# A change to a kernel

A Trainium2 kernel in raw Bass. Each change is traced through the code before it is run; then its result is given, and at the end why.

## The inputs

From the reference program:

~~~python
kernel_name = 'mk_decoder_postln_d4_seqx_r8_6d6d22'
~~~

The reference program's inputs, by name, type and shape:

~~~text
x: float32 [4, 512, 128]
ctx_1024: float32 [4, 154, 128]
mask_BxS2_if1: int32 [4, 154]
mask_BxSxS2_ik0: int32 [4, 512, 154]
mask_BxS2_bk0: bool [4, 154]
L0_attn_Wq: float32 [128, 128]
L0_attn_Wk: float32 [128, 128]
L0_attn_Wv: float32 [128, 128]
L0_xattn_w_q: float32 [128, 128]
L0_xattn_w_k: float32 [128, 128]
L0_xattn_w_v: float32 [128, 128]
L0_xattn_w_o: float32 [128, 128]
L0_ffn_gate_weight: float32 [16, 128]
L0_ffn_e_bias: float32 [16]
L0_ffn_gate_proj: float32 [16, 64, 128]
L0_ffn_up_proj: float32 [16, 64, 128]
L0_ffn_down_proj: float32 [16, 128, 64]
L1_attn_q_proj_weight: float32 [128, 128]
L1_attn_k_proj_weight: float32 [128, 128]
L1_attn_v_proj_weight: float32 [128, 128]
L1_attn_o_proj_weight: float32 [128, 128]
L1_xattn_Wq: float32 [128, 128]
L1_xattn_Wkv: float32 [16, 128]
L1_xattn_Wc: float32 [128, 128]
L1_ffn_ln_g: float32 [128]
L1_ffn_ln_b: float32 [128]
L1_ffn_attn_w: float32 [128, 128]
L1_ffn_attn_b: float32 [128]
L1_ffn_gate_w: float32 [128, 8]
L1_ffn_w1: float32 [8, 128, 512]
L1_ffn_b1: float32 [8, 512]
L1_ffn_w2: float32 [8, 512, 128]
L1_ffn_b2: float32 [8, 128]
L1_ffn_next_w: float32 [128, 128]
L1_ffn_next_b: float32 [128]
L2_attn_wq1: float32 [16, 128, 8]
L2_attn_wk1: float32 [16, 128, 8]
L2_attn_wq2: float32 [16, 128, 8]
L2_attn_wk2: float32 [16, 128, 8]
L2_attn_wv: float32 [16, 128, 8]
L2_attn_ln_gamma: float32 [128]
L2_attn_ln_beta: float32 [128]
L2_attn_lamb: float32 []
L2_xattn_W_kv: float32 [128, 256]
L2_xattn_b_kv: float32 [256]
L2_xattn_W_q: float32 [128, 128]
L2_xattn_b_q: float32 [128]
L2_xattn_W_o: float32 [128, 128]
L2_xattn_b_o: float32 [128]
L2_ffn_gate_w: float32 [128, 64]
L2_ffn_shared_gate_w: float32 [128, 1]
L2_ffn_shared_gate_up_w: float32 [128, 512]
L2_ffn_shared_down_w: float32 [256, 128]
L2_ffn_expert_gate_up_w: float32 [64, 128, 128]
L2_ffn_expert_down_w: float32 [64, 64, 128]
L3_attn_Wqkv: float32 [384, 128]
L3_attn_bqkv: float32 [384]
L3_attn_Wproj: float32 [128, 128]
L3_attn_bproj: float32 [128]
L3_attn_scale: float32 []
L3_xattn_ln_x_g: float32 [128]
L3_xattn_ln_x_b: float32 [128]
L3_xattn_ln_l_g: float32 [128]
L3_xattn_ln_l_b: float32 [128]
L3_xattn_q_gamma: float32 [64]
L3_xattn_k_gamma: float32 [64]
L3_xattn_W_q: float32 [128, 128]
L3_xattn_W_kv: float32 [128, 256]
L3_xattn_W_out: float32 [128, 128]
L3_xattn_b_out: float32 [128]
L3_ffn_Wqkv: float32 [6, 128, 3072]
L3_ffn_q_scale: float32 [6, 64]
L3_ffn_k_scale: float32 [6, 64]
L3_ffn_Wo: float32 [6, 1024, 128]
L3_ffn_ln_g: float32 [6, 128]
L3_ffn_ln_b: float32 [6, 128]
L3_ffn_W1: float32 [6, 128, 682]
L3_ffn_b1: float32 [6, 682]
L3_ffn_W2: float32 [6, 341, 128]
L3_ffn_b2: float32 [6, 128]
~~~

## The kernel

This version passes the check below. Parts that the changes do not touch are left out, as marked.

~~~python
from contextlib import ExitStack
import concourse.bass as bass
from concourse import mybir
F32 = mybir.dt.float32
BF16 = mybir.dt.bfloat16
I32 = mybir.dt.int32
U32 = mybir.dt.uint32
ALU = mybir.AluOpType
ACT = mybir.ActivationFunctionType
AX = mybir.AxisListType
P = 128
B, S, D = 4, 512, 128
CTX = 154
T = B * S
QT = S // P
NT = T // P
WINDOW = 32
# ... lines 18 to 32 left out
    def sbuf(name, shape, dtype=F32):
        _USED[name] = n = _USED.get(name, 0) + 1
        return stack.enter_context(nc.sbuf_tensor(f"{name}_{n}", shape, dtype))
# ... lines 36 to 52 left out
    def __init__(self, engine, sem, before=0):
        self.engine, self.sem, self.before, self.n = engine, sem, before, 0
# ... lines 55 to 62 left out
    sbuf = room(nc, stack)
# ... lines 64 to 71 left out
    g.ones = sbuf("ones_row", [1, S])
# ... lines 73 to 86 left out
def load_chip(nc, g, io):
    with ExitStack() as stack:
        s = signals(nc, stack, "loaded", "cast_done", "filled", "cleared", "patterns_done", "columns_ready",
                    "columns_stored")
        with nc.Block() as block:
            @block.tensor
            def _(pe):
                pe.wait_ge(g.cast_loaded, 112)
                pe.wait_ge(s["filled"], 1)
# ... lines 96 to 115 left out
            def _(dve):
                nc.vector.memset(g.ones_bf[:, :], 1.0).then_inc(s["filled"], 1)
                nc.vector.memset(g.power[:, :], -0.5).then_inc(s["filled"], 1)
                nc.vector.memset(g.zero[:, :], 0.0).then_inc(s["filled"], 1)
                nc.vector.memset(g.ones[:, :], 1.0).then_inc(s["filled"], 1)
# ... lines 121 to 128 left out
            def _(act):
                act.wait_ge(s["filled"], 4)
                nc.scalar.activation(g.warm[:, :], g.zero[:, :], ACT.Exp).then_inc(s["filled"], 1)
# ... lines 132 to 135 left out
        sbuf = room(nc, stack)
# ... lines 137 to 266 left out
        sbuf = room(nc, stack)
# ... lines 268 to 354 left out
def attend(nc, g, q_parts, k_parts, rows, out, context, causal=False, key_bias=None, mask=None):
# ... lines 356 to 365 left out
    RING = 4
    QUAD = PAIRS // 2
    with ExitStack() as stack:
        sbuf = room(nc, stack)
# ... lines 370 to 383 left out
        fills = RING + 2 * RING + 2
        tile_rows = rows[:, :, :].rearrange("p (k h) d -> p k h d", h=H)
        q_bank, k_bank, x_bank = g.bank[0], g.bank[1], g.bank[2]
        d_bank, t_bank, o_bank = (g.bank[3], g.bank[4]), (g.bank[5], g.bank[6]), g.bank[7]
# ... lines 388 to 456 left out
        def pe_turned_masks(pe, n, b, k):
            k0 = ktiles[k][0]
            for e in range(2):
                pe.wait_ge(s["exp_done"], n * 2 * C + (2 * k + e + 3))
# ... lines 461 to 466 left out
        def pe_turned(pe, n, ring, k):
# ... lines 468 to 471 left out
            for e in range(2):
                rows_e = slice(64 * e, 64 * e + 64)
                if plain:
                    pe.wait_ge(s["exp_done"], n * 2 * C + (2 * k + e + 3))
                nc.tensor.matmul(t_bank[e][:, q0:S], k_stack[ring][rows_e, k0:k0 + P], q_stack[ring][rows_e, q0:S],
                                 start=plain, stop=True, skip_group_check=True).then_inc(s["turned_ready"], 1)
        def pe_values(pe, n, a, k):
# ... lines 479 to 482 left out
            pe.wait_ge(s["exp_done"], n * 2 * C + (2 * k + 6))
# ... lines 484 to 489 left out
            ins.then_inc(s["values_done"], 1)
# ... lines 491 to 496 left out
        def act_exp(act, n, a, k):
            k0, kn = ktiles[k]
            q0 = k0 if causal else 0
            for e in range(2):
                act.wait_ge(s["turned_ready"], n * 2 * C + (2 * k + e + 1))
                act.wait_ge(s["values_done"], n * C + (k + 2))
                nc.scalar.activation(probs[(a * C + k) % RING][e][0:kn, q0:S], t_bank[e][0:kn, q0:S], ACT.Exp,
                                     scale=scale).then_inc(s["exp_done"], 1)
# ... lines 505 to 515 left out
        def act_heads(act, n, a, quads):
            u = a % 2
            act.wait_ge(s["values_done"], n * C + (C + 5))
            act.wait_ge(s["heads_ready"], quads + 1)
            half = slice(64 * u, 64 * u + 64)
            nc.scalar.activation(headsT[half, :], o_bank[half, :], ACT.Copy).then_inc(s["headsT_copied"], 1)
# ... lines 522 to 559 left out
        with nc.Block() as block:
# ... lines 561 to 572 left out
            def _(pe):
# ... lines 574 to 599 left out
                pe.sem_inc(s["values_done"], 5)
                pe.sem_inc(s["heads_ready"], 1)
                pe.wait_ge(s["filled"], fills)
# ... lines 603 to 621 left out
            def _(act):
                def slot(n, b, a):
                    first = isinstance(n, int) and n == 0
# ... lines 625 to 640 left out
                act.sem_inc(s["exp_done"], 4)
# ... lines 642 to 649 left out
            def _(pool):
                pool.wait_ge(s["filled"], fills)
# ... lines 652 to 658 left out
            def _(dve):
# ... lines 660 to 671 left out
                for buffer in (*k_stack, *(buffer for couple in probs for buffer in couple)):
                    nc.vector.memset(buffer[:, :], 0.0).then_inc(s["filled"], 1)
                for buffer in pair_rows:
                    nc.vector.memset(buffer[:, :, :, :], 0.0).then_inc(s["filled"], 1)
                dve.wait_ge(s["filled"], fills)
# ... lines 677 to 686 left out
def load(nc, g, copies, ones=(), zeros=()):
    with ExitStack() as stack:
        s = signals(nc, stack, "loaded", "filled")
        with nc.Block() as block:
# ... lines 691 to 696 left out
            def _(dve):
                for buffers, value in ((ones, 1.0), (zeros, 0.0)):
                    for dst in buffers:
                        nc.vector.memset(dst, value).then_inc(s["filled"], 1)
# ... lines 701 to 703 left out
def context_attention_0(nc, g, io):
    with ExitStack() as stack:
        sbuf = room(nc, stack)
# ... lines 707 to 713 left out
        load(nc, g, [(w[n][:, :], io[f"L0_xattn_w_{n}"]) for n in w] +
             [(keep[:, :], io["mask_BxS2_if1"].rearrange("b s -> (b s)").unsqueeze(0))],
             ones=(rows[:, :, :],), zeros=(key_bias[:, :, :],))
# ... lines 717 to 730 left out
        sbuf = room(nc, stack)
# ... lines 732 to 741 left out
def remembered_attention_1(nc, g, io):
    with ExitStack() as stack:
        sbuf = room(nc, stack)
# ... lines 745 to 753 left out
        load(nc, g, [(w["q"][:, :], io["L1_xattn_Wq"]), (w["k"][:, :], io["L1_xattn_Wk16"]),
                     (w["v"][:, :], io["L1_xattn_Wv16"]), (w["o"][:, :], io["L1_xattn_Wc"]),
                     (iota[:, :], io["c_iota"])],
             ones=(rows[:, :, :], ones_column[:, :]), zeros=(key_bias[:, :, :], taken[:, :]))
# ... lines 758 to 774 left out
        sbuf = room(nc, stack)
# ... lines 776 to 832 left out
        sbuf = room(nc, stack)
# ... lines 834 to 848 left out
        sbuf = room(nc, stack)
# ... lines 850 to 895 left out
def context_attention_2(nc, g, io):
    with ExitStack() as stack:
        sbuf = room(nc, stack)
# ... lines 899 to 907 left out
        load(nc, g, [(w[n][:, :], io[f"L2_xattn_W_{n}"]) for n in w] +
# ... lines 909 to 911 left out
             ones=(rows[:, :, :],), zeros=(mask[1][:, :],))
# ... lines 913 to 925 left out
def spread_experts(nc, g, combine, n_experts, parts):
    with ExitStack() as stack:
        sbuf = room(nc, stack)
        split = sbuf("split", [P, 3, NT, n_experts], BF16)
# ... lines 930 to 1002 left out
def experts(nc, g, weights, n_pairs, n_experts, parts, select, yT):
    half = T // 2
    with ExitStack() as stack:
        sbuf = room(nc, stack)
# ... lines 1007 to 1012 left out
        s = signals(nc, stack, "filled", "w_loaded0", "w_loaded1", "w_used", "up_ready", "gated_done", "product_done",
# ... lines 1014 to 1016 left out
        with nc.Block() as block:
# ... lines 1018 to 1027 left out
            def _(pe):
                def up(h, a, m, u, blk):
                    n = m * 2 + blk
                    pe.wait_ge(s["hidden_done"], n + 1)
                    x = g.xT[:, ds(h * half + blk * S, S)]
# ... lines 1033 to 1035 left out
                    for j in range(3):
                        ins = nc.tensor.matmul(weight_bank[:, :], select[0:n_experts, ds(a * P, P)],
                                               parts[0:n_experts, j, ds(h * half + blk * S, S)],
                                               start=(j == 0), stop=(j == 2))
                    ins.then_inc(s["up_ready"], 1)
                def down(m, u, blk):
                    pe.wait_ge(s["hidden_done"], m * 2 + (blk + 3))
                    ins = nc.tensor.matmul(g.bank[blk][:, :], w[u][:, 2 * P:3 * P], hidden[blk][:, :],
                                           start=False, stop=True, skip_group_check=True)
# ... lines 1045 to 1047 left out
                pe.wait_ge(s["filled"], 1)
# ... lines 1049 to 1068 left out
            def _(act):
                act.sem_inc(s["y_stored"], 2)
                nc.scalar.activation(scrap[:, :], g.zero[:, :], ACT.Silu).then_inc(s["warmed"], 1)
                with act.Fori(0, 2) as h:
# ... lines 1073 to 1079 left out
                    for blk in range(2):
                        nc.scalar.activation(yT[:, ds(h * half + blk * S, S)], g.bank[blk][:, :],
# ... lines 1082 to 1085 left out
            def _(dve):
                nc.vector.memset(nothing[:, :], 0.0).then_inc(s["filled"], 1)
# ... lines 1088 to 1101 left out
def grouped_experts_0(nc, g, io):
    E, G, K = 16, 4, 4
    with ExitStack() as stack:
        sbuf = room(nc, stack)
# ... lines 1106 to 1108 left out
        with ExitStack() as inner:
# ... lines 1110 to 1116 left out
            total = sbuf("total", [P, NT])
# ... lines 1118 to 1121 left out
            s = signals(nc, inner, "exp_done", "routed")
            with nc.Block() as block:
                @block.scalar
                def _(act):
                    nc.scalar.activation(scores[:, :, :], logits[:, :, :], ACT.Exp, scale=-1.0).then_inc(s["exp_done"], 1)
                @block.vector
                def _(dve):
# ... lines 1129 to 1131 left out
                    dve.wait_ge(s["exp_done"], 1)
# ... lines 1133 to 1136 left out
                    first = True
                    for i in range(E // G):
                        for j in range(i + 1, E // G):
                            dst = best2 if first else pair
                            step(tt(dst[:, :, :], of[:, :, :, i], of[:, :, :, j], ALU.add))
                            if not first:
                                step(tt(best2[:, :, :], best2[:, :, :], pair[:, :, :], ALU.max))
                            first = False
# ... lines 1145 to 1155 left out
                    step(nc.vector.tensor_reduce(total[:, :], scores[:, :, :], AX.X, ALU.add))
                    step(ts(total[:, :], total[:, :], 1e-20, None, ALU.add))
                    step(nc.vector.reciprocal(total[:, :], total[:, :]))
                    step(tt(scores[:, :, :], scores[:, :, :], total[:, :].unsqueeze(2).to_broadcast([P, NT, E]), ALU.mult))
# ... lines 1160 to 1163 left out
def limited_experts_2(nc, g, io):
# ... lines 1165 to 1167 left out
    with ExitStack() as stack:
        sbuf = room(nc, stack)
# ... lines 1170 to 1172 left out
        with ExitStack() as inner:
# ... lines 1174 to 1177 left out
            most, total = sbuf("router_most", [P, NT]), sbuf("total", [P, NT])
# ... lines 1179 to 1184 left out
            load(nc, g, [(w[:, :], io["L2_ffn_router"]), (choose_f[:, :], io["c_select65"]),
                         (buf.goes_on[:, :, :], io["c_goes_on64"]), (before_f[:, :], io["c_before"])],
                 ones=(all_ones[:, :],))
            router_logits(nc, g, w, C, logits)
            s = signals(nc, inner, "shifted", "exp_done", "routed", "chosen_done", "counted")
            with nc.Block() as block:
                @block.scalar
                def _(act):
                    nc.scalar.activation(combine[:, :, E], logits[:, :, E], ACT.Exp, scale=-1.0).then_inc(s["exp_done"], 1)
                    act.wait_ge(s["shifted"], 2)
                    nc.scalar.activation(probs[:, :, :], logits[:, :, 0:E], ACT.Exp).then_inc(s["exp_done"], 1)
                @block.tensor
                def _(pe):
                    pe.wait_ge(s["chosen_done"], 1)
                    for t in range(NT):
                        dst = g.bank[t // 8][:, (t % 8) * E:(t % 8 + 1) * E]
                        nc.tensor.matmul(dst, before[:, :], chosen[:, t, :], start=True, stop=False,
                                         skip_group_check=True)
                        ins = nc.tensor.matmul(dst, all_ones[:, :], running[:, t, :], start=False, stop=True,
                                               skip_group_check=True)
                    ins.then_inc(s["counted"], 1)
                @block.vector
                def _(dve):
# ... lines 1208 to 1217 left out
                    dve.wait_ge(s["exp_done"], 2)
                    step(nc.vector.tensor_reduce(total[:, :], probs[:, :, :], AX.X, ALU.add))
                    step(nc.vector.reciprocal(total[:, :], total[:, :]))
                    step(tt(probs[:, :, :], probs[:, :, :], wide(total[:, :]), ALU.mult))
# ... lines 1222 to 1228 left out
                    step(nc.vector.tensor_reduce(total[:, :], probs[:, :, :], AX.X, ALU.add))
                    step(nc.vector.reciprocal(total[:, :], total[:, :]))
                    step(tt(probs[:, :, :], probs[:, :, :], wide(total[:, :]), ALU.mult))
# ... lines 1232 to 1246 left out
        sbuf = room(nc, stack)
# ... lines 1248 to 1400 left out
def linear_attention_3(nc, g, io):
    SMALL = 1e-3
    with ExitStack() as stack:
        sbuf = room(nc, stack)
# ... lines 1405 to 1414 left out
        ones = sbuf("ones", [P, S])
        load(nc, g, [(w[:, :], io["L3_attn_Wqkv"]), (w_o[:, :], io["L3_attn_Wproj"]),
                     (columns[:, :], io["L3_attn_columns"]), (same_head[:, :], io["c_same_head"])],
             ones=(ones[:, :],))
        s = signals(nc, stack, "qkv_ready", "lin_done", "low_done", "exp_done", "chain", "match_done", "denom_ready",
                    "y_done", "out_ready", "out_done")
        with nc.Block() as block:
# ... lines 1422 to 1435 left out
            def _(act):
                act.sem_inc(s["out_done"], 1)
                with act.Fori(0, B) as b:
                    for j in range(2):
                        act.wait_ge(s["low_done"], b * 2 + (j + 1))
                        nc.scalar.activation(low[j][:, :], low[j][:, :], ACT.Exp).then_inc(s["exp_done"], 1)
# ... lines 1442 to 1445 left out
            def _(dve):
                dve.sem_inc(s["lin_done"], 3)
                with dve.Fori(0, B) as b:
# ... lines 1449 to 1460 left out
                    dve.wait_ge(s["exp_done"], b * 2 + 2)
# ... lines 1462 to 1465 left out
                    step(nc.vector.tensor_tensor_scan(k_sum[:, :], ones[:, :], feat[1][:, :], 0.0, ALU.mult, ALU.add))
                    nc.vector.tensor_tensor(match[:, :], feat[0][:, :], k_sum[:, :], ALU.mult).then_inc(s["match_done"], 1)
                    step(nc.vector.tensor_tensor_scan(kv_sum[:, :], ones[:, :], kv[:, :], 0.0, ALU.mult, ALU.add))
# ... lines 1469 to 1476 left out
def sparse_or_soft_attention_0(nc, g, io):
    with ExitStack() as stack:
        sbuf = room(nc, stack)
# ... lines 1480 to 1483 left out
        with ExitStack() as inner:
            sbuf = room(nc, inner)
            absolute, all_ones = sbuf("absolute", [P, 1]), sbuf("all_ones", [P, P])
            s = signals(nc, inner, "summed", "total", "flagged")
            with nc.Block() as block:
                @block.vector
                def _(dve):
# ... lines 1491 to 1493 left out
                    dve.wait_ge(s["total"], 1)
# ... lines 1495 to 1498 left out
                def _(pe):
                    pe.wait_ge(s["summed"], 2)
                    nc.tensor.matmul(g.bank[0][:, 0:1], all_ones[:, :], absolute[:, :], start=True,
                                     stop=True).then_inc(s["total"], 1)
# ... lines 1503 to 1514 left out
def backwards(view, first, count):
    part = view[:, :, first:first + count]
# ... lines 1517 to 1520 left out
def sorted_attention(nc, g, w, flag, no_flag, y):
    steps = list(sorting_steps())
    with ExitStack() as stack:
        sbuf = room(nc, stack)
# ... lines 1525 to 1530 left out
        ones = sbuf("srt_ones", [P, S])
# ... lines 1532 to 1535 left out
        s = signals(nc, stack, "src_copied", "qk_ready", "qk_copied", "v_ready", "v_copied", "scores_ready",
                    "scores_copied", "chain", "max_done", "shifted", "soft_done", "scale_done", "soft_scaled",
                    "weights_done", "turned", "turned_copied", "y_ready", "y_copied", "filled")
        n_chain = 2 * len(steps) + 1 + QT + 5 + QT + 3
        with nc.Block() as block:
# ... lines 1541 to 1639 left out
            def _(dve):
                def sort(b, u, step, chain):
                    src_buf, dst = scores[u], buf_a
                    for size, mirrored in steps:
                        half = size // 2
                        a = src_buf[:, :, :].rearrange("p t (n m) -> p (t n) m", m=size)
                        o = dst[:, :, :].rearrange("p t (n m) -> p (t n) m", m=size)
                        low, high = a[:, :, 0:half], a[:, :, half:size]
                        if mirrored:
                            low_back, high_back = backwards(a, 0, half), backwards(a, half, half)
                        else:
                            low_back, high_back = low, high
                        nc.vector.tensor_tensor(o[:, :, 0:half], low, high_back, ALU.max).then_inc(s["chain"], 1)
                        nc.vector.tensor_tensor(o[:, :, half:size], low_back, high, ALU.min).then_inc(s["chain"], 1)
# ... lines 1654 to 1657 left out
                nc.vector.memset(ones[:, :], 1.0).then_inc(s["filled"], 1)
                dve.wait_ge(s["filled"], 1)
                dve.sem_inc(s["soft_scaled"], 1)
                dve.sem_inc(s["turned"], 1)
                with dve.Fori(0, B // 2) as i:
                    for u in range(2):
# ... lines 1664 to 1668 left out
                        first = buf_a[:, :, 0]
                        dve.wait_ge(s["soft_scaled"], b * QT + 1)
                        nc.vector.tensor_scalar(minus_max[:, :], first, -1.0, None, ALU.mult).then_inc(s["max_done"], 1)
                        step(nc.vector.tensor_tensor(buf_b[:, :, :], buf_a[:, :, :],
                                                     first.unsqueeze(2).to_broadcast([P, QT, S]), ALU.subtract))
                        dve.wait_ge(s["turned"], b * QT + 1)
                        for t in range(QT):
                            step(nc.vector.tensor_tensor_scan(buf_c[:, t, :], ones[:, :], buf_b[:, t, :], 0.0,
# ... lines 1677 to 1701 left out
def latent_attention_3(nc, g, io):
    HEADS, WIDE = 2, 64
    TILES = QT + 2
    ALL = TILES * P
    FLOOR = 1e8
    with ExitStack() as stack:
        sbuf = room(nc, stack)
# ... lines 1709 to 1711 left out
        v = [sbuf(f"lat_v{b}", [P, TILES, D]) for b in range(B)]
# ... lines 1713 to 1718 left out
def latent_projections(nc, g, io, qT, kT, v, bias_columns, bias_rows, w_out, b_out):
    HEADS, WIDE = 2, 64
    TILES = QT + 2
    ALL = TILES * P
    with ExitStack() as stack:
        sbuf = room(nc, stack)
# ... lines 1725 to 1730 left out
        mean_of = sbuf("lat_mean_of", [P, HEADS, WIDE])
        stats, moments = sbuf("lat_stats", [P, 2, TILES, 6]), sbuf("lat_moments", [P, 2, TILES, 2])
        shifted, rstd = sbuf("lat_shifted", [P, 2, TILES]), sbuf("lat_rstd", [P, 2, TILES])
        z = [sbuf(f"lat_z{u}", [P, TILES, D]) for u in range(2)]
# ... lines 1735 to 1742 left out
        with nc.Block() as block:
# ... lines 1744 to 1758 left out
            def _(pool):
                for b in range(B):
                    u = b % 2
                    pool.wait_ge(s["moments_done"], (b + 1) * TILES)
                    nc.gpsimd.tensor_scalar(shifted[:, u, :], moments[:, u, :, 1], EPS, None, ALU.add).then_inc(s["shift_done"], 1)
                    pool.wait_ge(s["shift_done"], b + 1)
                    if b >= 2:
                        pool.wait_ge(s["normal_done"], (b - 1) * TILES)
                    nc.gpsimd.tensor_tensor(rstd[:, u, :], shifted[:, u, :], g.power[:, 0:TILES], ALU.pow).then_inc(s["rstd_done"], 1)
            @block.tensor
            def _(pe):
                def turn(b):
                    pe.wait_ge(s["normal_done"], (b + 1) * TILES)
                    if b:
                        pe.wait_ge(s["zT_copied"], b * 2)
                    for t in range(TILES):
# ... lines 1775 to 1777 left out
                def products(b):
# ... lines 1779 to 1789 left out
                    for t in range(QT, TILES):
# ... lines 1791 to 1808 left out
                for b in range(B):
                    for i, n in enumerate((P, narrow)):
                        ins = nc.tensor.matmul(g.bank[7][0:n, b * 2 + i:b * 2 + i + 1],
                                               key_bias[0:1, b * CTX + i * P:b * CTX + i * P + n], g.ones[0:1, 0:1],
# ... lines 1813 to 1870 left out
            def _(dve):
                def source(b, t):
                    return g.x[:, b * QT + t, :] if t < QT else context[:, b, t - QT, :]
                def statistics(b):
                    u = b % 2
                    if b == 0:
                        for t in range(TILES):
# ... lines 1878 to 1880 left out
                    else:
                        for t in range(TILES):
                            nc.vector.bn_stats(stats[:, u, t, :], source(b, t)).then_inc(s["stats_done"], 1)
                    dve.wait_ge(s["stats_done"], (b + 1) * TILES)
                    if b >= 2:
                        dve.wait_ge(s["shift_done"], b - 1)
                    for t in range(TILES):
                        nc.vector.bn_aggr(moments[:, u, t, :], stats[:, u, t, :]).then_inc(s["moments_done"], 1)
                def normalise(b):
                    u = b % 2
                    dve.wait_ge(s["moments_done"], (b + 1) * TILES)
# ... lines 1892 to 1894 left out
                    for t in range(TILES):
# ... lines 1896 to 1915 left out
                for h in range(HEADS):
# ... lines 1917 to 1925 left out
                for h in range(HEADS):
                    nc.vector.tensor_scalar(bias_rows[h * WIDE:h * WIDE + 1, :, :], valid[:, :].rearrange("o (b k) -> o b k", b=B),
                                            0.0, MASKED, ALU.is_equal, ALU.mult).then_inc(s["bias_done"], 1)
                dve.wait_ge(s["turned_bias"], 1)
                nc.vector.tensor_copy(bias_columns[:, :, 0],
                                      g.bank[7][:, 0:2 * B].rearrange("p (b i) -> p b i", b=B)[:, :, 0]).then_inc(s["bias_done"], 1)
                nc.vector.tensor_copy(bias_columns[0:narrow, :, 1],
                                      g.bank[7][0:narrow, 0:2 * B].rearrange("p (b i) -> p b i", b=B)[:, :, 1]).then_inc(s["setup"], 1)
                for b in range(B):
                    copy_k(b)
                    if b + 2 < B:
                        statistics(b + 2)
                    if b + 1 < B:
                        normalise(b + 1)
                    scale(b)
                dve.wait_ge(s["bias_done"], 4)
        clear(nc, s)
# ... lines 1943 to 1949 stand in the diff
        sbuf = room(nc, stack)
        ones = sbuf("lat_ones", [P, WIDE])
        ones_bf = sbuf("lat_ones_bf", [P, P], BF16)
        maxima = sbuf("lat_maxima", [P, 2, HEADS, QT, 2])
        minus_max, left = sbuf("lat_minus_max", [P, HEADS, QT]), sbuf("lat_left", [P, HEADS, QT])
        max_parts = sbuf("lat_max_parts", [P, QT, HEADS, WIDE], BF16)
# ... lines 1956 to 1965 stand in the diff
        def half(e):
            return slice(WIDE * e, WIDE * e + WIDE)
        def buffer(b, k, e):
            return last_probs[e] if k == LAST else probs[(b * LAST + k) % RING][e]
        with nc.Block() as block:
            @block.tensor
            def _(pe):
                def direct(b, q):
                    n = b * QT + q
                    if n:
                        pe.wait_ge(s["max_done"], n * 2)
                    here = slice(q * P, (q + 1) * P)
                    for e in range(HEADS):
                        nc.tensor.matmul(g.bank[2 + e][:, 0:CTX], ones_bf[half(e), :], bias_rows[half(e), b, :],
                                         start=True, stop=False, skip_group_check=True)
                    for e in range(HEADS):
                        nc.tensor.matmul(g.bank[2 + e][:, 0:CTX], qT[b][half(e), here], kT[b][half(e), S:S + CTX],
                                         start=False, stop=True, skip_group_check=True)
                    for e in range(HEADS):
                        nc.tensor.matmul(g.bank[e][:, :], qT[b][half(e), here], kT[b][half(e), 0:S],
# ... lines 1986 to 1994 left out
                    ins.then_inc(s["max_turned"], 1)
                def turned(b, k):
                    m = b * TILES + k
                    if k == 0:
                        pe.wait_ge(s["rows_copied"], b + 1)
                    if m:
                        pe.wait_ge(s["exp_done"], m * 2)
                    for e in range(HEADS):
                        nc.tensor.matmul(g.bank[4 + e][:, :], ones_bf[half(e), :], max_rows[half(e), :],
                                         start=True, stop=False, skip_group_check=True)
                    for e in range(HEADS):
                        nc.tensor.matmul(g.bank[4 + e][:, :], kT[b][half(e), k * P:(k + 1) * P], qT[b][half(e), :],
                                         start=False, stop=True, skip_group_check=True).then_inc(s["turned_ready"], 1)
                def values(b, k):
# ... lines 2009 to 2023 stand in the diff
                turn_maxima(0)
                for b in range(B):
                    for k in range(TILES):
                        turned(b, k)
                        if b + 1 < B and k < QT:
                            direct(b + 1, k)
                        if b + 1 < B and k == LAST:
                            turn_maxima(b + 1)
                        if k:
# ... lines 2033 to 2039 stand in the diff
                    m = b * TILES + k
                    kn = narrow if k == LAST else P
# ... lines 2042 to 2047 stand in the diff
                                             bias=bias).then_inc(s["exp_done"], 1)
                def copy_rows(b):
                    act.wait_ge(s["max_turned"], b + 1)
                    if b:
# ... lines 2052 to 2058 stand in the diff
                    act.wait_ge(s["sum_log_done"], b + 1)
                    nc.scalar.activation(sum_inv[:, :], sum_log[:, :], ACT.Exp, scale=-1.0).then_inc(s["sum_inv_done"], 1)
                act.wait_ge(s["filled"], fills)
                copy_rows(0)
                for b in range(B):
                    for k in range(TILES):
                        exps(b, k)
                        if k == 0 and b:
                            inverse_sums(b - 1)
                        if k == LAST and b + 1 < B:
                            copy_rows(b + 1)
# ... lines 2070 to 2077 stand in the diff
                    parts = max_parts[:, :, :, :].rearrange("p q e i -> p e q i")
                    nc.gpsimd.tensor_copy(parts[:, :, :, 0], minus_max[:, :, :]).then_inc(s["first_done"], 1)
                    pool.wait_ge(s["first_done"], b + 1)
                    nc.gpsimd.tensor_tensor(left[:, :, :], minus_max[:, :, :], parts[:, :, :, 0], ALU.subtract).then_inc(s["left_done"], 1)
                    pool.wait_ge(s["left_done"], b + 1)
# ... lines 2083 to 2088 stand in the diff
                    n, u = b * QT + q, b % 2
                    dve.wait_ge(s["direct_ready"], n * 2 + 2)
                    nc.vector.tensor_reduce(maxima[:, u, :, q, 0], g.banks[:, 0:2, :], AX.X, ALU.max).then_inc(s["max_done"], 1)
                    nc.vector.tensor_reduce(maxima[:, u, :, q, 1], ctx_scores, AX.X, ALU.max).then_inc(s["max_done"], 1)
                    if q == QT - 1:
                        dve.wait_ge(s["max_done"], n * 2 + 2)
                        if b:
                            dve.wait_ge(s["third_done"], b)
                        nc.vector.tensor_reduce(minus_max[:, :, :], maxima[:, u], AX.X, ALU.max,
# ... lines 2098 to 2103 stand in the diff
                nc.vector.memset(ones_bf[:, :], 1.0).then_inc(s["filled"], 1)
                nc.vector.memset(max_parts[:, :, :, :], 0.0).then_inc(s["filled"], 1)
                for e in range(HEADS):
                    nc.vector.memset(last_probs[e][:, :], 0.0).then_inc(s["filled"], 1)
                for q in range(QT):
                    maximum(0, q)
                for b in range(B):
                    for q in range(QT):
                        if b + 1 < B:
                            maximum(b + 1, q)
                        if q == 0 and b:
                            heads(b - 1)
                heads(B - 1)
        clear(nc, s)
def local_attention_layers_3(nc, g, io):
    LAYERS, HEADS, WIDE = 6, 16, 64
    HP = HEADS * WIDE // P
    QK, QKV = 2 * P, 3 * P
    INNER = 341
    CHUNKS = [(c, min(P, INNER - c)) for c in range(0, INNER, P)]
# ... lines 2124 to 2126 left out
    half = WIDE // 2
    HALF = S // 2
    BLOCK = 2 * WINDOW
# ... lines 2130 to 2132 left out
    PIECE = WINDOW // 2
    LAST = HP - 1
    with ExitStack() as stack:
        sbuf = room(nc, stack)
# ... lines 2137 to 2162 left out
        ones = sbuf("loc_ones", [P, WIDE])
# ... lines 2164 to 2175 left out
        load(nc, g, [(base[:, :, :, :], io["c_rotary"])],
             ones=(head_ones[:, :], ones[:, :]),
             zeros=(kT[0][:, 0:WINDOW], kT[1][:, 0:WINDOW], max_parts[:, :, :], xs[:, 0:1], xf[:, 0:1],
                    adder_of[0][:, :], adder_of[1][:, :]))
        s = signals(nc, stack, "qkv_loaded", "scales_loaded", "o_loaded", "pack_loaded", "state_ready", "table_done",
# ... lines 2181 to 2184 left out
                    "turned_ready", "exp_done", "values_done", "edge_sent0", "edge_sent1", "heads_picked",
                    "sum_log_done", "sum_inv_done", "heads_done", "o_ready", "y_half_done", "y_mid_done",
# ... lines 2187 to 2201 left out
        with nc.Block() as block:
            @block.sync
            def _(sp):
# ... lines 2205 to 2207 left out
                def edges(first, count):
                    with sp.Fori(0, count // 2) as j:
                        for u in range(2):
                            edge(first + j * 2 + u, u)
                def weights_in(part):
                    return w_qkv[:, part * HP * QKV:(part + 1) * HP * QKV]
                def whole_layer(layer, following, u):
                    first = layer * (B * HP)
                    edges(first, 4)
# ... lines 2217 to 2219 left out
                    edges(first + 4, 6)
# ... lines 2221 to 2229 left out
                    edges(first + 10, B * HP - 10)
                sp.dma_start(weights_in(0), io["L3_ffn_Wqkv"][0]).then_inc(s["qkv_loaded"], 16)
                sp.dma_start(scales[:, :], io["L3_ffn_scales"][0]).then_inc(s["scales_loaded"], 16)
                for h in range(2):
                    for r in range(2):
                        first = BLOCK + r * WINDOW + h * PIECE
                        sp.dma_start(adder_of[h][first:first + 3, r * BLOCK:(r + 1) * BLOCK],
# ... lines 2237 to 2243 left out
            def _(pool):
# ... lines 2245 to 2286 left out
                def batch(k, f):
                    for hp in range(HP):
                        n = k * HP + hp
                        if hp == LAST:
# ... lines 2291 to 2304 left out
            def _(pe):
# ... lines 2306 to 2320 left out
                def turn_max(n):
                    pe.wait_ge(s["third_done"], n + 1)
                    for t in range(QT):
                        at, cols = BLOCK + (t // 2) * WINDOW, (t % 2) * SPAN // 2
                        ins = nc.tensor.matmul(g.bank[2][at:at + WINDOW, cols:cols + SPAN // 2], max_parts[:, t, :],
                                               doubled[:, :], start=True, stop=True, skip_group_check=True)
# ... lines 2327 to 2335 left out
                def turned(n, u):
                    when(pe, "heads_done", n)
                    pe.wait_ge(s["rows_copied"], n + 1)
                    for h in range(2):
                        nc.tensor.matmul(g.bank[4 + h][:, 0:SPAN], adder_of[h][:, :], adder[:, :],
                                         start=True, stop=False, skip_group_check=True)
                    for j in (*range(NB), -1):
                        for r in range(2):
                            for i, cols, qs in blocks(r):
# ... lines 2345 to 2347 left out
                                for h in range(2):
                                    rows = slice(h * WIDE, (h + 1) * WIDE)
                                    ins = nc.tensor.matmul(g.bank[4 + h][r * BLOCK:(r + 1) * BLOCK, cols],
                                                           kT[u][rows, key:key + BLOCK],
                                                           qT[u][rows, r * HALF + qs.start:r * HALF + qs.stop],
                                                           start=False, stop=(j == -1), skip_group_check=True)
                    ins.then_inc(s["turned_ready"], 1)
                def direct(m, u):
# ... lines 2356 to 2360 left out
                    for h in range(2):
                        nc.tensor.matmul(g.bank[2 + h][:, 0:SPAN], g.ident_bf[:, :], band_direct[:, :, :],
                                         start=True, stop=False, skip_group_check=True)
                    for t in range(QT):
                        for e in range(2):
                            first = (2 * t + e) * BLOCK
                            for h in range(2):
                                rows = slice(h * WIDE, (h + 1) * WIDE)
                                ins = nc.tensor.matmul(g.bank[2 + h][e * BLOCK:(e + 1) * BLOCK, t * SEEN:(t + 1) * SEEN],
                                                       qT[u][rows, first:first + BLOCK], kT[u][rows, first:first + SEEN],
                                                       start=False, stop=(t == QT - 1), skip_group_check=True)
                    ins.then_inc(s["direct_ready"], 1)
                def values(n, u):
                    pe.wait_ge(s[f"edge_sent{u}"], n * 8 + (16 - 8 * u))
                    hold(pe, s, s["exp_done"], n * 2 + 2)
                    for first, of_v in ((0, True), (HALF, False)):
                        for j in (*range(NB), -1):
                            for r in range(2):
                                keys = slice(r * BLOCK, (r + 1) * BLOCK)
                                for i, cols, qs in blocks(r):
                                    if i != j:
                                        continue
                                    for h in range(2):
                                        at = slice(h * WIDE, (h + 1) * WIDE)
                                        if not of_v:
                                            lhs = ones[keys, :]
# ... lines 2387 to 2390 left out
                                        ins = nc.tensor.matmul(g.bank[4 + r][at, first + qs.start:first + qs.stop], lhs,
                                                               probs[keys, h, cols], start=(j == 0 and of_v),
                                                               stop=False, skip_group_check=True)
                    ins.then_inc(s["values_done"], 1)
                def project_out(f, part):
                    pe.wait_ge(s["o_loaded"], (f // B) * 16 + 16)
                    pe.wait_ge(s["heads_done"], f * HP + (part + 1) * HP // 2)
# ... lines 2398 to 2412 left out
                def hidden(f, banks, at, name):
                    pe.wait_ge(s["zT_copied"], f + 1)
                    for c in CHUNK_ORDER:
                        first, width = CHUNKS[c]
                        nc.tensor.matmul(g.bank[banks[c]][0:width, :], pack[:, at + first:at + first + width], zT[:, :],
# ... lines 2418 to 2425 left out
                def batch(k, f):
                    now = ((k // B) % 2) * (HP * QKV)
                    following = (((k + 1) // B) % 2) * (HP * QKV)
                    for hp in range(HP):
                        n, u = k * HP + hp, hp % 2
                        next_v = now + (hp + 1) * QKV if hp < LAST else following
# ... lines 2432 to 2438 left out
                        if hp == LAST:
# ... lines 2440 to 2453 left out
                        if f is not None and hp == LAST:
# ... lines 2455 to 2502 left out
            def _(act):
# ... lines 2504 to 2516 left out
                def copy_v(m, u):
                    act.wait_ge(s["v_ready"], m + 1)
                    when(act, "values_done", m - 1)
# ... lines 2520 to 2529 left out
                def exps(n):
                    act.wait_ge(s["turned_ready"], n + 1)
                    for h in range(2):
                        nc.scalar.activation(probs[:, h, :], g.bank[4 + h][:, 0:SPAN], ACT.Exp).then_inc(s["exp_done"], 1)
                def inverse_sums(n):
                    act.wait_ge(s["values_done"], n + 1)
                    when(act, "heads_done", n)
                    nc.scalar.activation(sum_log[:, :].rearrange("p (r q) -> p r q", r=2), sum_part,
                                         ACT.Ln).then_inc(s["sum_log_done"], 1)
                    act.wait_ge(s["sum_log_done"], n + 1)
                    nc.scalar.activation(sum_inv[:, :], sum_log[:, :], ACT.Exp, scale=-1.0).then_inc(s["sum_inv_done"], 1)
# ... lines 2541 to 2614 left out
            def _(dve):
                def groups(view):
                    return view.rearrange("p t (e d) -> p (t e) d", d=WIDE)
                def rotate(m, j):
# ... lines 2619 to 2623 left out
                    src = g.bank[3 * j][:, :].rearrange("p (e two d) -> p e two d", two=2, d=half)[:, :, ::-1, :]
                    nc.vector.tensor_tensor(
                        sin_part[:, tiles, :].rearrange("p t (e two d) -> p (t e) two d", two=2, d=half), src,
                        table[:, 1, tiles, :].rearrange("p t (e two d) -> p (t e) two d", two=2, d=half),
# ... lines 2628 to 2648 left out
                def heads_out(n, hp, o_parts):
                    dve.wait_ge(s["sum_inv_done"], n + 1)
                    if o_parts is not None:
                        dve.wait_ge(s["o_ready"], o_parts)
                    nc.vector.tensor_tensor(headsT[:, hp * S:(hp + 1) * S].rearrange("p (r q) -> p r q", r=2), value_part,
                                            sum_inv[:, :].rearrange("p (r q) -> p r q", r=2),
                                            ALU.mult).then_inc(s["heads_done"], 1)
# ... lines 2656 to 2779 left out
                heads_out(BATCHES * HP - 1, LAST, f * 2)
# ... lines 2781 to 2807 left out
def _constants(np):
# ... lines 2809 to 2817 left out
    ones = np.zeros((1, P), np.float32)
    top = np.zeros((6, P), np.float32)
    for e in range(2):
        for part in range(3):
            ones[0, 64 * e + MAX_ROW + part] = 1
            top[2 * part + e, 64 * e + MAX_ROW + part] = 1
    c["c_ones_pattern"], c["c_max_pattern"] = ones, top
# ... lines 2825 to 2831 left out
    for e in (16, 64):
        on = np.ones((P, NT, e), np.float32)
        on[:, :, 0] = 0
        c[f"c_goes_on{e}"] = on
    c["c_before"] = np.triu(np.ones((P, P), np.float32), 1)
    c["c_same_head"] = np.kron(np.eye(H, dtype=np.float32), np.ones((DH, DH), np.float32))
# ... lines 2838 to 2926 left out
~~~

## The check

Each version is built for the chip and then run in the instruction-level simulator with its race detector on. The run must end, and the outputs must be finite and agree with the reference within bounds. A version can fail by a data race, a semaphore race, a deadlock, NaN or inf, wrong values, a read of memory that it has not written, or a refusal by the build. The simulator fills memory that was never written with NaN and refuses most reads of bytes that still belong to an earlier tile. The race detector takes semaphore waits and drains, with what follows from them, as order. Queue order serves between TensorE's matmuls and transposes, except in the row-tile case below; on another engine it does not order a compute instruction's write after an earlier compute instruction's read, whatever the distance. It also counts as data races, when nothing orders them, two engines on one PSUM bank and 32-partition quadrant, reads included; two matmuls from different row tiles of one tiling mode into one bank and quadrant; and two Pool instructions in which different Q7 cores both read or both write the same 16 partitions, the cores being counted from each operand's start partition. A wait on an engine's compute instruction covers its earlier compute instructions. Most reads of SBUF or PSUM bytes last written under another tensor's name are refused, padding included.

## Change 1, to the kernel above

~~~diff
--- before.py
+++ after.py
@@ -1943,7 +1943,7 @@
 def latent_heads(nc, g, qT, kT, v, bias_columns, bias_rows, headsT):
     HEADS, WIDE = 2, 64
     TILES = QT + 2
-    RING = 3
+    RING = 4
     LAST = TILES - 1
     narrow = CTX - P
     with ExitStack() as stack:
@@ -1956,10 +1956,11 @@
         max_rows = sbuf("lat_max_rows", [P, S], BF16)
         probs = [[sbuf(f"lat_probs{i}_{e}", [P, S]) for e in range(HEADS)] for i in range(RING)]
         last_probs = [sbuf(f"lat_last_probs{e}", [P, S]) for e in range(HEADS)]
+        totals = [[sbuf(f"lat_totals{u}_{e}", [P, S]) for e in range(HEADS)] for u in range(2)]
         sum_log, sum_inv = sbuf("lat_sum_log", [P, S]), sbuf("lat_sum_inv", [P, S])
         s = signals(nc, stack, "filled", "direct_ready", "max_done", "minus_done", "first_done", "left_done",
                     "second_done", "third_done", "max_turned", "rows_copied", "turned_ready", "exp_done",
-                    "values_done", "sum_log_done", "sum_inv_done", "heads_done")
+                    "values_done", "added", "sums_ready", "sum_log_done", "sum_inv_done", "heads_done")
         fills = 3 + HEADS
         x_bank, o_bank, sum_bank = g.bank[3], g.bank[6], g.bank[7]
         ctx_scores = g.banks[:, 2:4, 0:CTX]
@@ -2009,15 +2010,20 @@
                     m = b * TILES + k
                     pe.wait_ge(s["exp_done"], m * 2 + 2)
                     if k == 0 and b:
-                        pe.wait_ge(s["sum_log_done"], b)
                         pe.wait_ge(s["heads_done"], b)
                     for e in range(HEADS):
-                        nc.tensor.matmul(o_bank[half(e), :], v[b][:, k, half(e)], buffer(b, k, e)[:, :],
-                                         start=(k == 0), stop=(k == LAST), skip_group_check=True)
+                        ins = nc.tensor.matmul(o_bank[half(e), :], v[b][:, k, half(e)], buffer(b, k, e)[:, :],
+                                               start=(k == 0), stop=(k == LAST), skip_group_check=True)
+                        if e:
+                            ins.then_inc(s["values_done"], 1)
+                def sums(b):
+                    pe.wait_ge(s["added"], (b + 1) * LAST * HEADS)
+                    if b:
+                        pe.wait_ge(s["sum_log_done"], b)
                     for e in range(HEADS):
-                        ins = nc.tensor.matmul(sum_bank[half(e), :], ones[:, :], buffer(b, k, e)[:, :],
-                                               start=(k == 0), stop=(k == LAST), skip_group_check=True)
-                    ins.then_inc(s["values_done"], 1)
+                        ins = nc.tensor.matmul(sum_bank[half(e), :], ones[:, :], totals[b % 2][e][:, :],
+                                               start=True, stop=True, skip_group_check=True)
+                    ins.then_inc(s["sums_ready"], 1)
                 pe.wait_ge(s["filled"], fills)
                 for q in range(QT):
                     direct(0, q)
@@ -2033,7 +2039,9 @@
                             values(b, k - 1)
                         elif b:
                             values(b - 1, LAST)
+                            sums(b - 1)
                 values(B - 1, LAST)
+                sums(B - 1)
             @block.scalar
             def _(act):
                 def exps(b, k):
@@ -2042,6 +2050,9 @@
                     bias = g.zero[0:kn, 0:1] if k < QT else bias_columns[0:kn, b, k - QT:k - QT + 1]
                     if m >= RING:
                         act.wait_ge(s["values_done"], m - RING + 1)
+                        old_b, old_k = (m - RING) // TILES, (m - RING) % TILES
+                        if old_b or old_k:
+                            act.wait_ge(s["added"], (old_b * LAST + old_k) * HEADS)
                     for e in range(HEADS):
                         act.wait_ge(s["turned_ready"], m * 2 + e + 1)
                         nc.scalar.activation(buffer(b, k, e)[0:kn, :], g.bank[4 + e][0:kn, :], ACT.Exp,
@@ -2052,7 +2063,7 @@
                         act.wait_ge(s["turned_ready"], b * TILES * 2)
                     nc.scalar.activation(max_rows[:, :], x_bank[:, :], ACT.Copy).then_inc(s["rows_copied"], 1)
                 def inverse_sums(b):
-                    act.wait_ge(s["values_done"], (b + 1) * TILES)
+                    act.wait_ge(s["sums_ready"], b + 1)
                     if b:
                         act.wait_ge(s["heads_done"], b)
                     nc.scalar.activation(sum_log[:, :], sum_bank[:, :], ACT.Ln).then_inc(s["sum_log_done"], 1)
@@ -2070,8 +2081,18 @@
                 inverse_sums(B - 1)
             @block.gpsimd
             def _(pool):
-                pool.wait_ge(s["filled"], fills)
-                for b in range(B):
+                def add(b, k):
+                    pool.wait_ge(s["exp_done"], (b * TILES + k) * 2 + 2)
+                    if k == 1 and b >= 2:
+                        pool.wait_ge(s["sums_ready"], b - 1)
+                    for e in range(HEADS):
+                        total = totals[b % 2][e]
+                        if k > 1:
+                            pool.wait_ge(s["added"], (b * LAST + k - 2) * HEADS + e + 1)
+                        first = buffer(b, 0, e) if k == 1 else total
+                        nc.gpsimd.tensor_tensor(total[:, :], first[:, :], buffer(b, k, e)[:, :],
+                                                ALU.add).then_inc(s["added"], 1)
+                def split(b):
                     pool.wait_ge(s["minus_done"], b + 1)
                     if b:
                         pool.wait_ge(s["max_turned"], b)
@@ -2083,6 +2104,13 @@
                     nc.gpsimd.tensor_copy(parts[:, :, :, 1], left[:, :, :]).then_inc(s["second_done"], 1)
                     pool.wait_ge(s["second_done"], b + 1)
                     nc.gpsimd.tensor_tensor(parts[:, :, :, 2], left[:, :, :], parts[:, :, :, 1], ALU.subtract).then_inc(s["third_done"], 1)
+                pool.wait_ge(s["filled"], fills)
+                split(0)
+                for b in range(B):
+                    for k in range(1, TILES):
+                        if k == LAST and b + 1 < B:
+                            split(b + 1)
+                        add(b, k)
             @block.vector
             def _(dve):
                 def maximum(b, q):
@@ -2098,6 +2126,7 @@
                                                 negate=True).then_inc(s["minus_done"], 1)
                 def heads(b):
                     dve.wait_ge(s["sum_inv_done"], b + 1)
+                    dve.wait_ge(s["values_done"], (b + 1) * TILES)
                     nc.vector.tensor_tensor(headsT[:, b * S:(b + 1) * S], o_bank[:, :], sum_inv[:, :],
                                             ALU.mult).then_inc(s["heads_done"], 1)
                 nc.vector.memset(ones[:, :], 1.0).then_inc(s["filled"], 1)
~~~

### Trace

1. The diff, hunk by hunk.
- `RING = 3` becomes `RING = 4`: `probs` gains one pair of `[P, S]` fp32 buffers.
- `totals` is new, 2 x 2 buffers `[P, S]` fp32; the semaphores `added` and `sums_ready` are new.
- `values(b, k)`: the per-tile matmuls into `sum_bank` (bank 7) go, with the `sum_log_done` wait; `values_done` moves to the second `o_bank` matmul. `sums(b)` is new and multiplies `ones` with `totals` into bank 7.
- PE calls `sums(b - 1)` after `values(b - 1, LAST)`, and `sums(B - 1)` at the end.
- `exps` gains a wait on `added`, computed from `m - RING`.
- `inverse_sums` waits `sums_ready` instead of `values_done`.
- Pool gains `add(b, k)`; the maxima splitting becomes `split(b)`, interleaved with the adds.
- DVE `heads` gains a wait on `values_done`.

2. Constants. S = 512, P = 128, so QT = 4, TILES = 6, LAST = 5, HEADS = 2, B = 4, and narrow = 154 - 128 = 26. Growth in SBUF is 2 x 2048 + 4 x 2048 = 12288 bytes per partition. The total cannot be formed, since many allocations are left out.

3. Ring slots. `probs[(b * LAST + k) % RING]` serves k = 0..4, and k = 5 uses `last_probs`. For b = 0, k = 0,1,2,3 take slots 0,1,2,3, and k = 4 takes slot 0 again. For b = 1, k = 0 has index 5, slot 1; k = 4 has index 9, slot 1 again. In general tile (b, 4) reuses the slot of tile (b, 0).

4. Do the values reads order the reuse? `act.wait_ge(s["values_done"], m - RING + 1)` at (0,4), m = 4, waits 1: values(0,0) is done, the PE reader of slot 0. At (1,0), m = 6, it waits 3, and the earlier user of slot 1 is tile (0,1), values number 2. At (1,3), m = 9, the wait is 6 and the earlier user of slot 0 is (0,4), number 5. The `values_done` increment now sits on the e = 1 matmul, which the PE completes after e = 0, since the Trainium skill's TensorE page has matmuls complete in program order. The PE reads are covered.

5. The new readers are the adds. `add(b, k)` for k = 1..5 increments `added` twice, so after `add(b, k)` the count is (b * 5 + k) * 2. It reads `buffer(b, k, e)`, and for k = 1 it also reads `first = buffer(b, 0, e)`. So tile (b, 0) is read by `add(b, 1)`, and its release is at b * 10 + 2.

6. Does the new wait in `exps` cover each reuse? The target is `(old_b * LAST + old_k) * HEADS`.
- (1,0), m = 6: old is (0,2), wait 4. The slot's earlier user is (0,1), released at 2. Covered.
- (1,3), m = 9: old is (0,5), wait 10. Earlier user (0,4), released at 8. Covered.
- (1,5), m = 11: old is (1,1), wait 12. `last_probs` was read by `add(0, 5)`, released at 10. Covered.
- (0,4), m = 4: old is (0,0). `if old_b or old_k:` is false, so no wait at all. The slot's earlier user is (0,0), read by `add(0, 1)`, released only at 2. Not covered by this wait.
- (1,4), m = 10: old is (1,0), wait (5 + 0) * 2 = 10. The slot is read by `add(1, 1)`, released at 12. Not covered.
- (3,4), m = 22: old is (3,0), wait 30; needed 32. Not covered.

7. Does another path order `add(0, 1)` before `exps(0, 4)`? The ACT instruction waits `values_done` >= 1 and `turned_ready` >= 9 for e = 0. Earlier ACT waits are for `filled`, `max_turned` 1 and the same signals of tiles 0 to 3, with `exps(0, 0..3)` having m < 4 and no ring wait.
- `turned_ready` 9 comes from `turned(0, 4)`, which waits `exp_done` >= 8, an ACT signal.
- Before it the PE runs `values(0, 0..2)`, waiting `exp_done`, and `direct(1, 0..3)`, waiting `max_done`. The values_done of tile 0 also rests on `exp_done`.
- `max_done` comes from DVE `maximum`, which waits `direct_ready`; `maximum(1, 3)` also waits `third_done` >= 1, which `split(0)` gives. Pool runs `split(0)` before `add(0, 1)`, so that says nothing of the add.
- The first PE wait on `added` is in `sums(0)`, issued after `turned(1, 0)`, later than tile (0,4). `turn_maxima(1)` needs `split(1)`, but it is called at k = LAST, after `turned(0, 4)`.
No printed edge leads from `add(0, 1)` to `exps(0, 4)`. Lines 1986 to 1994 hold the end of `direct` and `turn_maxima`; they are not among the changed lines, so they cannot name the new `added`.

8. What the overlap is: Pool reads `probs[0][e]` rows 0..127 in `add(0, 1)` as `first[:, :]`, while ACT writes `probs[0][e][0:128, :]` in `exps(0, 4)`. A write after a read on different engines with no semaphore order is a data race by the check, whether or not Pool is fast enough in practice. Unlike a late value, it does not depend on timing for the detector.

9. Could a deadlock come earlier? `exps(1, 3)` needs `added` 10, which sits behind `split(1)`. `split(1)` needs `minus_done` 2 from `maximum(1, 3)`, fed by `direct(1, 3)` at PE b = 0, k = 3, and `max_turned` 1. Both are early. `turned(1, 0)` needs `rows_copied` 2, from `turn_maxima(1)` after `split(1)`; Pool reaches that after `add(0, 4)`, `exp_done` 10. `sums(0)` needs `added` 10, after `exp_done` 12, before which ACT waits on none of it. `inverse_sums(0)` comes after `exps(1, 0)`, so PE reaches `sums(0)`. `heads(0)` needs `sum_inv_done` 1 and `values_done` 6, both then given. No cycle.

10. Other new accesses. `totals` of b = 2 is first written after `sums_ready` >= 1, so `sums(0)` has read it. In-place adds wait for the previous add of the same e: at (0,2), e = 0, `added` >= 1; e = 1, >= 2. All Pool operands start at partition 0 in SBUF, which suits the cores and the PSUM ban. Padding rows of `last_probs` are zeroed before `filled`. `sums(b)` overwrites bank 7 after `sum_log_done` b, and the `heads` wait covers the o_bank read. These close.

11. Weighing: the unordered pair of step 7 recurs in every batch and is met first in batch 0, at tile (0,4). Space is an open point without a total. The forecast is a data race between Pool's `add(b, 1)` read of tile 0's buffer and ACT's write of tile 4 into the same slot.

Verdict before the run: it fails with a data race (chance of passing: 4 in 100).

### Result

The version failed with a data race.

~~~text
RaceCondition: Single-core race (core 0)
WRITE(lat_probs0_0_1) without proper synchronization with prior op READ(lat_probs0_0_1) which is Pool instruction #1106, but this WRITE is only synchronized with Pool instructions through #1105.
Prior Instruction I-25919 :  PL TensorTensor wait:S[exp_done_10]>=4 out=[dt.float32@lat_totals0_0_1_set:[[512, 128], [1, 512]]] in=[dt.float32@lat_probs0_0_1_set:[[512, 128], [1, 512]], dt.float32@lat_probs1_0_1_set:[[512, 128], [1, 512]]] op=AluOpType.add  update:S[added_1]++1
Current Instruction I-25762 : ACT Activation wait:S[turned_ready_7]>=9 out=[dt.float32@lat_probs0_0_1_set:[[512, 128], [1, 512]]] in=[dt.float32@banks_set+2048:[[4096, 128], [1, 512]], dt.float32@lat_bias_columns_1_set:[[8, 128], [1, 1]], 1, 0] func=ActivationFunctionType.Exp  update:S[exp_done_10]++1
~~~

## Trying a fix

Steps 6 to 8 found this fault: Pool #1106, waiting `exp_done` 4, is `add(0, 1)` for e = 0, reading `lat_probs0_0_1`; the ACT write waiting `turned_ready` 9 is `exps(0, 4)`. The wait must count `add(b, 1)` when `old_k` is 0.

~~~diff
--- before.py
+++ after.py
@@ -2052,6 +2052,5 @@
                         act.wait_ge(s["values_done"], m - RING + 1)
                         old_b, old_k = (m - RING) // TILES, (m - RING) % TILES
-                        if old_b or old_k:
-                            act.wait_ge(s["added"], (old_b * LAST + old_k) * HEADS)
+                        act.wait_ge(s["added"], (old_b * LAST + max(old_k, 1)) * HEADS)
                     for e in range(HEADS):
                         act.wait_ge(s["turned_ready"], m * 2 + e + 1)
~~~

At tiles (0,4), (1,4), (2,4) and (3,4) the wait becomes 2, 12, 22 and 32, exactly the release by `add(b, 1)`; other targets stay. That add needs only tiles 0 and 1 of its batch, earlier adds and splits, and from b = 2 `sums(b - 2)`, so no cycle appears. No space is added. A fault hidden behind the first remains possible, but the other ring reuses recount as covered. Chance of passing: 90 in 100.

The patched version passed the check.

The run confirms that the new target orders the slot's last Pool read before its reuse in all four batches; the patched version was not run on a chip. It cures the fault and keeps `RING = 4`, `totals` and the Pool sums. ACT can no longer start tile (b, 4) before `add(b, 1)` ends. Some unchanged targets order more than the reuse needs: (1,0) waits 4 where 2 would do.

## Why change 1 failed

The deciding rule is the check's: a write after another engine's read needs a semaphore order. The Trainium skill's architecture overview also calls unsynchronised concurrent access a real hazard. Before the change only PE read `probs`, so `values_done` covered each reuse. Whether Pool would lag far enough on a chip to read new values is not run.

The trace in hindsight. The forecast was right. Steps 6 and 7 decided it and hold: the first found the short targets, the second closed the indirect paths. Step 7 reasoned past the left-out end of `direct` and `turn_maxima`, and the message agrees with it. Recounted, (2,4) falls short in the same way: it waits 20 and needs 22. Step 9 has one slip: it has ACT wait on none of `added` before `exp_done` 12, yet `exps(0, 5)`, m = 5, waits `added` >= 2. `add(0, 1)` gives that after `exp_done` 4, so there is still no cycle. The open space total of step 2 is settled, since the version was built and run, and the patched version keeps the same buffers.

To carry over. When a change gives a ring slot a second reader on another engine, work out for each reuse which instruction on each engine last reads the old contents, and check that semaphore waits, directly or through other waits, order that read before the new write, first tiles of each batch included.
